# A change to a kernel

A Trainium2 kernel in Tile for eight cores. Each change is traced through the code before it is run; then its result is given, and at the end why.

## The inputs

From the reference program:

~~~python
kernel_name = 'mk_seq_postln_d1_jaxref_r4_11ae71'
~~~

The reference program's inputs, by name, type and shape, before any split over the cores:

~~~text
L0_attn_x: bfloat16 [4, 2048, 256]
L0_attn_wq: bfloat16 [256, 256]
L0_attn_bq: bfloat16 [256]
L0_attn_wk: bfloat16 [256, 256]
L0_attn_bk: bfloat16 [256]
L0_attn_wv: bfloat16 [256, 256]
L0_attn_bv: bfloat16 [256]
L0_attn_wo: bfloat16 [256, 256]
L0_attn_bo: bfloat16 [256]
L0_ffn_W_r: bfloat16 [256, 256]
L0_ffn_W_k: bfloat16 [256, 256]
L0_ffn_W_v: bfloat16 [256, 256]
L0_ffn_mu_r: bfloat16 [256]
L0_ffn_mu_k: bfloat16 [256]
~~~

## The kernel

This version passes the check below.

~~~python
import numpy as np
import ml_dtypes
import concourse.bass as bass
from concourse import mybir
from concourse.kernels.custom_comms.operand import get_peer_info
from concourse.libnrt import ArmIdentity
BF = mybir.dt.bfloat16
F32 = mybir.dt.float32
ALU = mybir.AluOpType
ACTF = mybir.ActivationFunctionType
SHIFT = 82.0
NW = 8
VD = 17
def input_shard_spec():
    return {"L0_attn_x": (("core_a", "core_b"), None, None)}
def _consts():
    inwin = np.zeros((128, 32), np.float32)
    for j in range(32):
        for g in range(32):
            if j // 4 == g // 4:
                inwin[j, g] = inwin[64 + j, g] = 1
    rmask = np.ones((128, 9 * 8), np.float32)
    for w in range(8):
        rmask[:, w * 8 + w] = 0
    p = np.arange(128)
    mE = ((p // 16) % 2 == 0).astype(np.float32)[:, None]
    blk = (p[:, None] // 16 == np.arange(8)[None, :]).astype(np.float32)
    parts = dict(blk=blk, ident=np.eye(128, dtype=np.float32), mE=mE, mO=1 - mE, inwin=inwin, rmask=rmask)
    off, cols, arrs = {}, 0, []
    for k, v in parts.items():
        off[k] = (cols, v.shape[1])
        cols += v.shape[1]
        arrs.append(v)
    sel = np.zeros((64, 1024), np.float32)
    for w in range(NW):
        for a in range(4):
            sel[w * 4 + a, w * 128 + 32 * a] = 1
        sel[32 + w, w * 128:(w + 1) * 128] = 1
    bf = ml_dtypes.bfloat16
    glob = np.arange(128) % 32 == 0
    mk = np.zeros((128, NW, 192), np.float32)
    mk[:, :, 0:128] = 1 + (glob[:, None] & glob[None, :])[:, None, :]
    for w in range(NW):
        mk[:, w, 128:] = glob[:, None]
        mk[:, w, 128 + 4 * w:132 + 4 * w] = 0
    return np.concatenate(arrs, 1).astype(bf), off, sel.astype(bf), mk.reshape(128, -1).astype(bf)
DUE0, PERIOD = 30.0, 2.6
ACTN = (7, 6, 5, 4, 3, 2)
VERBOSE = False
SEEDS = ()
RZ_MIN = 1e-34
RANGE = 1.6e8
class Sched:
    def __init__(self, psum):
        self.ops, self.by, self.psum, self.due = [], {}, psum, {}
    def op(self, name, engs, fn, deps=(), alloc=None, frees=None, ready=0.0, due=None):
        assert name not in self.by, name
        o = dict(name=name, engs=engs, fn=fn, deps=list(deps), alloc=alloc, frees=frees, ready=ready, due=due)
        self.ops.append(o)
        self.by[name] = o
    def run(self):
        order, pending = [], {o["name"]: o for o in self.ops}
        succ = {o["name"]: [] for o in self.ops}
        for o in self.ops:
            for d in o["deps"]:
                succ[d].append(o["name"])
        lst = {}
        def late(n):
            if n not in lst:
                o = self.by[n]
                t = 1e6 if o["due"] is None else o["due"]
                hop = 0.2 if "PE" in o["engs"] else 0.12
                for s in succ[n]:
                    t = min(t, late(s) - hop)
                lst[n] = t - min(o["engs"].values())
            return lst[n]
        for o in self.ops:
            late(o["name"])
        for sd in SEEDS:
            g = np.random.default_rng(sd)
            for i in g.integers(len(self.ops), size=8):
                lst[self.ops[i]["name"]] += 2.5 * g.standard_normal()
        users = {}
        for o in self.ops:
            if o["frees"]:
                users[o["frees"]] = users.get(o["frees"], 0) + 1
        bufs = {k: [0.0] * n for k, n in self.psum.items()}
        held, done, free_at, t = {}, {}, {}, 0.0
        engines = sorted({e for o in self.ops for e in o["engs"]})
        while pending:
            nxt, started = 1e9, False
            ready = []
            for o in pending.values():
                if any(d not in done for d in o["deps"]):
                    continue
                tr = max([o["ready"]] + [done[d][0] + (0.2 if done[d][1] == "PE" else 0.12) for d in o["deps"]])
                if o["alloc"]:
                    if not bufs[o["alloc"]]:
                        continue
                    tr = max(tr, min(bufs[o["alloc"]]) + 0.1)
                if tr > t + 1e-9:
                    nxt = min(nxt, tr)
                else:
                    ready.append(o)
            ready.sort(key=lambda o: lst[o["name"]])
            for o in ready:
                idle = [e for e in o["engs"] if free_at.get(e, 0.0) <= t + 1e-9]
                if not idle:
                    nxt = min(nxt, min(free_at[e] for e in o["engs"]))
                    continue
                if o["alloc"] and not (bufs[o["alloc"]] and min(bufs[o["alloc"]]) + 0.1 <= t + 1e-9):
                    continue
                e = min(idle, key=lambda e: o["engs"][e])
                quick = min(o["engs"], key=lambda e: max(free_at.get(e, 0.0), t) + o["engs"][e])
                if quick != e:
                    nxt = min(nxt, free_at[quick])
                    continue
                if e == "PE" and o["alloc"]:
                    o["gap"] = t - max(free_at.get(e, 0.0), min(bufs[o["alloc"]]) + 0.1)
                end = t + o["engs"][e]
                free_at[e] = end
                done[o["name"]] = (end, e)
                order.append((t, e, o))
                del pending[o["name"]]
                started = True
                if o["alloc"]:
                    b = min(bufs[o["alloc"]])
                    bufs[o["alloc"]].remove(b)
                    held[o["name"]] = [o["alloc"], users[o["name"]], 0.0]
                if o["frees"]:
                    f = held[o["frees"]]
                    f[1] -= 1
                    f[2] = max(f[2], end)
                    if f[1] == 0:
                        bufs[f[0]].append(f[2])
            if not started:
                assert nxt < 1e9, list(pending)[:5]
                t = nxt
        self.done = done
        self.span = max(v[0] for v in done.values())
        return order
def kernel(tc, ins, outs):
    nc = tc.nc
    out = outs[0]
    x = ins["L0_attn_x"].rearrange("b s c -> (b s) c")
    cpack, coff, sel_np, mk_np = _consts()
    cdram = nc.inline_tensor(cpack)
    seldram = nc.inline_tensor(sel_np)
    mkdram = nc.inline_tensor(mk_np)
    hsel_np = np.zeros((8, 8, 2), np.float32)
    for c in range(8):
        if c % 2 == 1:
            hsel_np[c, c - 1, :] = 1
    hsel_dram = nc.inline_tensor(hsel_np.astype(ml_dtypes.bfloat16).reshape(64, 2))
    with (
        tc.sbuf_pool(name="cst", bufs=1) as cst,
        tc.sbuf_pool(name="wk", bufs=3) as wk,
        tc.psum_pool(name="ps_s", bufs=1) as ps_s,
        tc.psum_pool(name="ps_m", bufs=4) as ps_m,
    ):
        T = {"warm": 0}
        mtile_last = [None]
        def mtile(shape, name, dt=F32):
            full = ps_m.tile([128, 512], dt, name=name, tag="m")
            for _ in range(T["warm"]):
                nc.tensor.matmul(full[:, 0:256], lhsT=ones[:, 0:128], rhs=ones[:], start=True, stop=True,
                                 skip_group_check=True)
            T["warm"] = 0
            mtile_last[0] = full
            n = int(np.prod(shape[1:]))
            v = full[0:shape[0], 0:n]
            if len(shape) == 3:
                v = v.rearrange("p (a b) -> p a b", a=shape[1])
            elif len(shape) == 4:
                v = v.rearrange("p (a b c) -> p a b c", a=shape[1], b=shape[2])
            return v
        C = cst.tile([128, cpack.shape[1]], BF, name="C")
        nc.scalar.dma_start(out=C[:], in_=cdram[:, :])
        def cc_(k):
            o, n = coff[k]
            return C[:, o:o + n]
        ident = cc_("ident")
        wnat = {k: cst.tile([128, 2, 256], BF, name="n_" + k) for k in ["wq", "wk", "wv", "wo", "W_r", "W_k", "W_v"]}
        def wload(eng, k):
            src = ins["L0_attn_" + k] if k[0] == "w" else ins["L0_ffn_" + k]
            eng.dma_start(out=wnat[k][:], in_=src.rearrange("(h p) c -> p h c", p=128))
        wload(nc.scalar, "wq")
        wload(nc.scalar, "wk")
        nshift = cst.tile([128, 1], F32, name="nshift")
        nc.vector.memset(nshift[:], -SHIFT)
        nhalf = cst.tile([128, 1], F32, name="nhalf")
        nc.vector.memset(nhalf[:], -0.5)
        scr = cst.tile([128, 1], F32, name="scr")
        nc.scalar.activation(scr[:], nshift[:], ACTF.Exp)
        ones = cst.tile([128, 256], BF, name="ones")
        nc.vector.memset(ones[:], 1.0)
        BR = cst.tile([128, 2, 256], BF, name="BR")
        nc.gpsimd.memset(BR[:], 0.0)
        nc.gpsimd.dma_start(out=BR[0:1, 1, :], in_=ins["L0_attn_bk"][None, :])
        nc.gpsimd.dma_start(out=BR[0:1, 0, :], in_=ins["L0_attn_bq"][None, :])
        BR2 = cst.tile([128, 4, 256], BF, name="BR2")
        nc.vector.memset(BR2[:], 0.0)
        pid = nc.sync.partition_id()
        own = (pid % 2) * 1024
        oth = 1024 - (pid % 2) * 1024
        xo = cst.tile([128, NW, 256], BF, name="xo")
        xt_ = cst.tile([128, NW, 256], BF, name="xt_")
        xg = cst.tile([64, 256], BF, name="xg")
        hsel = cst.tile([8, 2], BF, name="hsel")
        SEL = cst.tile([128, 1024], BF, name="SEL")
        def xload(w0, n):
            nc.sync.dma_start(
                out=xo[:, w0:w0 + n, :],
                in_=x[bass.ds(own + 128 * w0, 128 * n), :].rearrange("(w p) c -> p w c", p=128))
        xload(6, 2)
        xload(4, 2)
        wload(nc.sync, "wv")
        nc.sync.dma_start(out=xg[0:32, :], in_=x[bass.ds(own, 1024), :].rearrange("(g s) c -> g s c", s=32)[:, 0, :])
        nc.sync.dma_start(out=xg[32:64, :], in_=x[bass.ds(oth, 1024), :].rearrange("(g s) c -> g s c", s=32)[:, 0, :])
        xload(0, 4)
        nc.sync.dma_start(out=xt_[:], in_=x[bass.ds(oth, 1024), :].rearrange("(w p) c -> p w c", p=128))
        nc.sync.dma_start(out=SEL[0:64, :], in_=seldram[:, :])
        for i, k in enumerate(["L0_ffn_mu_r", "L0_ffn_mu_k", "L0_attn_bv", "L0_attn_bo"]):
            nc.sync.dma_start(out=BR2[0:1, i, :], in_=ins[k][None, :])
        wload(nc.sync, "wo")
        wload(nc.sync, "W_k")
        wload(nc.sync, "W_r")
        wload(nc.sync, "W_v")
        nc.sync.dma_start(out=hsel[:], in_=hsel_dram[bass.ds(pid * 8, 8), :])
        mEf = cst.tile([128, 2], F32, name="mEf")
        o0 = coff["mE"][0]
        nc.vector.tensor_copy(mEf[:], C[:, o0:o0 + 2])
        v17 = cst.tile([128, NW, 16, VD], BF, name="v17")
        nc.vector.memset(v17[:, :, :, 16:17], 1.0)
        vg = cst.tile([128, 16, VD], BF, name="vg")
        nc.gpsimd.memset(vg[:, :, 16:17], 1.0)
        FIX = cst.tile([128, 16, VD], BF, name="FIX")
        nc.vector.memset(FIX[:], 0.0)
        e0 = float(np.exp(-SHIFT))
        nc.vector.memset(FIX[32:40, :, 16:17], 1920.0 * e0)
        nc.gpsimd.memset(SEL[64:128, :], 0.0)
        BP = cst.tile([128, 256], BF, name="BP")
        nc.vector.memset(BP[:], 0.0)
        def copy(eng, dst, src):
            if eng == "ACT":
                nc.scalar.copy(dst, src)
            else:
                nc.vector.tensor_copy(dst, src)
        def scaled(eng, dst, src, col):
            if eng == "ACT":
                nc.scalar.activation(dst, src, ACTF.Copy, scale=col)
            else:
                nc.vector.tensor_scalar(dst, src, col, None, ALU.mult)
        S = Sched({"m": 4, "s": 1})
        op = S.op
        EV512 = {"ACT": 0.478, "DVE": 0.598}
        EVP512 = {"ACT": 0.571, "DVE": 0.658}
        EV256 = {"ACT": 0.264, "DVE": 0.331}
        EVP256 = {"ACT": 0.357, "DVE": 0.391}
        def ev(name, src, dst, dur=EV512, deps=()):
            op(name, dur, lambda e: copy(e, dst, T[src][:]), [src, *deps], frees=src)
        WT = {k: cst.tile([128, 2, 256], BF, name="T_" + k)
              for k in ("wq", "wk", "wv", "wo", "W_k", "W_r", "W_kA", "W_kB", "W_rA", "W_rB", "W_v")}
        def wtrans(k, ready):
            def f(e):
                if k == "wq":
                    T["warm"] = 9
                pt = T["t_" + k] = mtile([128, 2, 256], "wt")
                for kc in range(2):
                    for oh in range(2):
                        nc.tensor.matmul(pt[:, kc, oh * 128:(oh + 1) * 128],
                                         lhsT=wnat[k][:, oh, kc * 128:(kc + 1) * 128], rhs=ident,
                                         start=True, stop=True)
            op("t_" + k, {"PE": 0.27 if k != "wq" else 0.43}, f, alloc="m", ready=ready)
        for k, rdy in (("wq", 2.7), ("wk", 3.2), ("wv", 5.0), ("wo", 8.5)):
            wtrans(k, rdy)
            ev("T_" + k, "t_" + k, WT[k][:])
        def mu_cols(e):
            pvc = T["muc"] = mtile([128, 8], "pvc")
            for i in range(3):
                for hf in range(2):
                    nc.tensor.matmul(pvc[:, 2 * i + hf:2 * i + hf + 1], lhsT=BR2[:, i, hf * 128:(hf + 1) * 128],
                                     rhs=ident[:, 0:1], start=True, stop=True)
        muc = cst.tile([128, 2, 2, 2], F32, name="muc")
        bvc = cst.tile([128, 2], BF, name="bvc")
        def mu_ev(e):
            pvc = T["muc"]
            nc.vector.tensor_copy(muc[:, 0].rearrange("p a b -> p (a b)"), pvc[:, 0:4])
            nc.vector.tensor_scalar(muc[:, 1].rearrange("p a b -> p (a b)"), pvc[:, 0:4], -1.0, 1.0,
                                    ALU.mult, ALU.add)
            nc.vector.tensor_copy(bvc[:], pvc[:, 4:6])
        op("muc", {"PE": 0.3}, mu_cols, alloc="m", ready=8.0)
        op("muE", {"DVE": 0.3}, mu_ev, ["muc"], frees="muc")
        def bias_out(e):
            pbp = T["pbp"] = mtile([1, 256], "pbp")
            for kc in range(2):
                nc.tensor.matmul(pbp[:], lhsT=bvc[:, kc:kc + 1], rhs=WT["wo"][:, kc, :], start=(kc == 0), stop=False)
            nc.tensor.matmul(pbp[:], lhsT=ident[:, 0:1], rhs=BR2[:, 3, :], start=False, stop=True)
        op("pbp", {"PE": 0.5}, bias_out, ["muE", "T_wo"], alloc="m")
        ev("BP", "pbp", BP[0:1, :], EV256)
        for k, mi, rdy in (("W_k", 1, 9.0), ("W_r", 0, 9.5)):
            wtrans(k, rdy)
            ev("T_" + k, "t_" + k, WT[k][:])
            for ab, n in ((0, "A"), (1, "B")):
                for kc in range(2):
                    op(f"T_{k}{n}{kc}", {"DVE": 0.2, "Pool": 0.89, "ACT": 0.36},
                       lambda e, k=k, n=n, kc=kc, ab=ab, mi=mi: scaled(
                           "ACT", WT[k + n][:, kc, :], WT[k][:, kc, :], muc[:, ab, mi, kc:kc + 1])
                       if e == "ACT" else (nc.gpsimd if e == "Pool" else nc.vector).tensor_scalar(
                           WT[k + n][:, kc, :], WT[k][:, kc, :], muc[:, ab, mi, kc:kc + 1], None, ALU.mult),
                       ["T_" + k, "muE"])
        wtrans("W_v", 10.0)
        op("T_W_v", EV512, lambda e: (
            nc.scalar.activation(WT["W_v"][:], T["t_W_v"][:], ACTF.Copy, scale=0.5) if e == "ACT" else
            nc.vector.tensor_scalar(WT["W_v"][:], T["t_W_v"][:], 0.5, None, ALU.mult)), ["t_W_v"], frees="t_W_v")
        KD = [f"T_W_k{n}{kc}" for n in "AB" for kc in range(2)]
        RD = [f"T_W_r{n}{kc}" for n in "AB" for kc in range(2)]
        okall = cst.tile([128, 131], F32, name="okall")
        WSQ = [cst.tile([128, 2, 256], BF, name=f"wsq{i}") for i in range(2)]
        R16 = cst.tile([128, 2, 8], BF, name="R16")
        Amx = cst.tile([128, 1], F32, name="Amx")
        BL = coff["blk"][0]
        def square(name, dst, src, deps, n=512, pool=False):
            engs = {"Pool": 0.1 + 0.0021 * n, "DVE": 0.08 + 0.00053 * n}
            if pool:
                del engs["DVE"]
            op(name, engs, lambda e: (
                nc.gpsimd if e == "Pool" else nc.vector).tensor_tensor(dst, src, src, ALU.mult), deps)
        BSQ = cst.tile([128, 2, 256], BF, name="BSQ")
        op("bsq", {"Pool": 1.2, "DVE": 0.35}, lambda e: (nc.gpsimd if e == "Pool" else nc.vector).tensor_tensor(BSQ[:], BR[:], BR[:], ALU.mult), [], ready=4.6)
        square("wsq", WSQ[0][:], WT["wq"][:], ["T_wq"], pool=True)
        square("wsk", WSQ[1][:], WT["wk"][:], ["T_wk"])
        def w_norm(e):
            p = T["wn"] = mtile([128, 2, 2], "wn")
            T["wnA"] = mtile_last[0][:, 256:272]
            for i in range(2):
                for t in range(2):
                    oc = slice(t * 128, t * 128 + 128)
                    for kc in range(2):
                        nc.tensor.matmul(p[:, i, t:t + 1], lhsT=WSQ[i][:, kc, oc], rhs=ones[:, 0:1], start=(kc == 0),
                                         stop=False)
                    nc.tensor.matmul(p[:, i, t:t + 1], lhsT=BSQ[:, i, oc], rhs=ones[:, 0:1], start=False, stop=True)
        op("wn", {"PE": 0.33}, w_norm, ["wsq", "wsk", "bsq"], alloc="m", ready=5.0)
        def w_prod(e):
            for t in range(2):
                nc.vector.tensor_scalar(R16[:, t, :], C[:, BL:BL + 8], T["wn"][:, 0, t:t + 1], T["wn"][:, 1, t:t + 1],
                                        ALU.mult, ALU.mult)
        op("wp", {"DVE": 0.38}, w_prod, ["wn"], frees="wn")
        op("wA", {"PE": 0.1}, lambda e: nc.tensor.matmul(
            T["wnA"], lhsT=ones[:, 0:128], rhs=R16[:].rearrange("p a b -> p (a b)"), start=True, stop=True), ["wp"])
        op("wM", {"DVE": 0.1}, lambda e: nc.vector.tensor_reduce(Amx[:], T["wnA"], axis=mybir.AxisListType.X,
                                                                 op=ALU.max), ["wA"], frees="wn")
        def gate(b, deps, parts):
            n = len(parts)
            badt = cst.tile([128, 4], BF, name=f"badt{b}")
            def norms(e):
                p = T[f"gn{b}"] = mtile([128, 8], "gn")
                for i, q in enumerate(parts):
                    for kc in range(2):
                        nc.tensor.matmul(p[:, i:i + 1], lhsT=q(kc), rhs=ones[:, 0:1], start=(kc == 0), stop=(kc == 1))
            op(f"gn{b}", {"PE": 0.06 * n}, norms, deps, alloc="m")
            n2 = cst.tile([128, 4], F32, name=f"n2{b}")
            def nsq(e):
                nc.vector.tensor_scalar(n2[:, 0:n], T[f"gn{b}"][:, 0:n], 256.0, None, ALU.max)
                nc.vector.tensor_tensor(n2[:, 0:n], n2[:, 0:n], n2[:, 0:n], ALU.mult)
            op(f"ga{b}", {"DVE": 0.27}, nsq, [f"gn{b}"], frees=f"gn{b}")
            op(f"gb{b}", {"DVE": 0.1}, lambda e: nc.vector.tensor_scalar(
                badt[:, 0:n], n2[:, 0:n], Amx[:], RANGE, ALU.mult, ALU.is_gt), [f"ga{b}", "wM"])
            def count(e):
                for i in range(n):
                    nc.tensor.matmul(T[f"gn{b}"][:, 4:5], lhsT=ones[:, 0:128], rhs=badt[:, i:i + 1], start=(i == 0),
                                     stop=(i == n - 1))
            op(f"gc{b}", {"PE": 0.06 * n}, count, [f"gb{b}"])
            op(f"gt{b}", {"DVE": 0.1}, lambda e: nc.vector.tensor_scalar(
                okall[:, 128 + b:129 + b], T[f"gn{b}"][:, 4:5], 0.5, 0.25, ALU.is_lt, ALU.mult), [f"gc{b}"],
               frees=f"gn{b}")
            if b:
                op(f"gm{b}", {"DVE": 0.1}, lambda e: nc.vector.tensor_scalar(
                    mEg[b][:], mEf[:], okall[:, 128 + b:129 + b], 4.0, ALU.mult, ALU.mult), [f"gt{b}"])
        mEg = [mEf, cst.tile([128, 2], F32, name="mE1"), cst.tile([128, 2], F32, name="mE2")]
        SCL = {3: 0, 2: 1, 1: 2, 0: 2}
        xsq = cst.tile([128, 2, 1024], BF, name="xsq")
        gsq = cst.tile([128, 2, 128], BF, name="gsq")
        xT = cst.tile([128, 2, 1024], BF, name="xT")
        qT = cst.tile([128, 2, 1024], BF, name="qT")
        kM = [cst.tile([128, 2, 1024], BF, name="kE"), cst.tile([128, 2, 1024], BF, name="kO")]
        kF = cst.tile([128, 2, 1024], BF, name="kF")
        def proj(key, wname, bi, rhs_of, n):
            p = T[key] = mtile([128, 2, n], "pp")
            for t in range(2):
                for kc in range(2):
                    nc.tensor.matmul(p[:, t, :], lhsT=WT[wname][:, kc, t * 128:(t + 1) * 128], rhs=rhs_of(kc),
                                     start=(kc == 0), stop=(kc == 1))
        bcol = cst.tile([128, 4], F32, name="bcol")
        def b_cols(e):
            p = T["bc"] = mtile([128, 4], "bc")
            for i in range(2):
                for t in range(2):
                    nc.tensor.matmul(p[:, 2 * i + t:2 * i + t + 1], lhsT=BR[:, i, t * 128:(t + 1) * 128],
                                     rhs=ident[:, 0:1], start=True, stop=True)
        op("bc", {"PE": 0.12}, b_cols, alloc="m", ready=4.5)
        op("BC", {"DVE": 0.07}, lambda e: nc.vector.tensor_copy(bcol[:], T["bc"]), ["bc"], frees="bc")
        def evb(name, src, dst, bi, dur):
            def f(e):
                for t in range(2):
                    col = bcol[:, 2 * bi + t:2 * bi + t + 1]
                    if e == "ACT":
                        nc.scalar.activation(dst[:, t], T[src][:, t], ACTF.Identity, bias=col)
                    else:
                        nc.vector.tensor_scalar(dst[:, t], T[src][:, t], col, None, ALU.add)
            op(name, dur, f, [src, "BC"], frees=src)
        EVB = {"ACT": 0.72, "DVE": 0.78}
        for pc, rdy in ((3, 3.6), (2, 4.1), (1, 6.0), (0, 6.0)):
            tk = slice(pc * 256, pc * 256 + 256)
            def xtr(e, pc=pc):
                pt = T[f"x{pc}"] = mtile([128, 2, 256], "xt")
                for i in range(2):
                    for kc in range(2):
                        nc.tensor.matmul(pt[:, kc, i * 128:(i + 1) * 128],
                                         lhsT=xo[:, 2 * pc + i, kc * 128:(kc + 1) * 128], rhs=ident,
                                         start=True, stop=True)
            op(f"x{pc}", {"PE": 0.36}, xtr, alloc="m", ready=rdy)
            ev(f"X{pc}", f"x{pc}", xT[:, :, tk])
            square(f"xs{pc}", xsq[:, :, tk], xT[:, :, tk], [f"X{pc}"], pool=pc < 3)
            op(f"q{pc}", {"PE": 0.5}, lambda e, pc=pc, tk=tk: proj(f"q{pc}", "wq", 0, lambda kc: xT[:, kc, tk], 256),
               [f"X{pc}", "T_wq"], alloc="m", ready=4.5)
            evb(f"Q{pc}", f"q{pc}", qT[:, :, tk], 0, EVB)
            op(f"k{pc}", {"PE": 0.5}, lambda e, pc=pc, tk=tk: proj(f"k{pc}", "wk", 1, lambda kc: xT[:, kc, tk], 256),
               [f"X{pc}", "T_wk"], alloc="m", ready=4.5)
            evb(f"KF{pc}", f"k{pc}", kF[:, :, tk], 1, EVB)
            for i in range(2):
                op(f"K{pc}{i}", {"DVE": 0.26, "Pool": 1.53}, lambda e, pc=pc, tk=tk, i=i: (
                    nc.gpsimd if e == "Pool" else nc.vector).tensor_scalar(
                        kM[i][:, :, tk], kF[:, :, tk], mEg[SCL[pc]][:, i:i + 1], None, ALU.mult),
                   [f"KF{pc}"] + ([f"gm{SCL[pc]}"] if pc != 3 else []))
            def pv(e, pc=pc):
                p = T[f"v{pc}"] = mtile([128, 2, 16, 16], "pv")
                for i in range(2):
                    w = pc * 2 + i
                    for kc in range(2):
                        nc.tensor.matmul(p[:, i], lhsT=xT[:, kc, w * 128:(w + 1) * 128], rhs=WT["wv"][:, kc, :],
                                         start=(kc == 0), stop=(kc == 1))
            op(f"v{pc}", {"PE": 0.46}, pv, [f"X{pc}", "T_wv"], alloc="m")
            ev(f"V{pc}", f"v{pc}", v17[:, 2 * pc:2 * pc + 2, :, 0:16])
        xgT = cst.tile([128, 2, 2, 64], BF, name="xgT")
        kgM = [cst.tile([128, 2, 64], BF, name="kgE"), cst.tile([128, 2, 64], BF, name="kgO")]
        qg = cst.tile([128, 2, 32], BF, name="qg")
        TB = cst.tile([128, 2, 2, 4, 32], F32, name="TB")
        EB = cst.tile([128, 2, 2, 4, 32], F32, name="EB")
        DG = cst.tile([128, 2, 4, 32], BF, name="DG")
        xrT = cst.tile([128, 2, 8], BF, name="xrT")
        def g_x(e):
            pg = T["gx"] = mtile([128, 4, 64], "pg")
            for kc in range(2):
                for d in range(2):
                    nc.tensor.matmul(pg[:, 2 * kc + d, :], lhsT=xg[:, kc * 128:(kc + 1) * 128],
                                     rhs=ident[0:64, 0:64], start=True, stop=True)
        SM = {"ACT": 0.25, "DVE": 0.2}
        op("gx", {"PE": 0.25}, g_x, alloc="m", ready=5.3)
        op("GX", EV256, lambda e: copy(e, xgT[:].rearrange("p a b c -> p (a b) c"), T["gx"][:]), ["gx"], frees="gx")
        square("gs_", gsq[:], xgT[:].rearrange("p a b c -> p a (b c)"), ["GX"], 256, pool=True)
        def tokens(w):
            return lambda kc: xsq[:, kc, w * 128:w * 128 + 128]
        gate(0, ["xs3"], [tokens(7), tokens(6)])
        gate(1, ["xs2", "gs_"], [tokens(5), tokens(4), lambda kc: gsq[:, kc, :]])
        gate(2, ["xs1", "xs0"], [tokens(w) for w in (3, 2, 1, 0)])
        op("gk", {"PE": 0.25}, lambda e: proj("gk", "wk", 1, lambda kc: xgT[:, kc, 0, :], 64), ["GX", "T_wk"], alloc="m")
        kgF = cst.tile([128, 2, 64], BF, name="kgF")
        evb("GKF", "gk", kgF, 1, {"ACT": 0.25, "DVE": 0.3})
        for i in range(2):
            op(f"GK{i}", {"DVE": 0.1, "Pool": 0.4}, lambda e, i=i: (nc.gpsimd if e == "Pool" else nc.vector).tensor_scalar(
                kgM[i][:], kgF[:], mEf[:, i:i + 1], None, ALU.mult), ["GKF"])
        op("gq", {"PE": 0.2}, lambda e: proj("gq", "wq", 0, lambda kc: xgT[:, kc, 0, 0:32], 32), ["GX", "T_wq"],
           alloc="m")
        evb("GQ", "gq", qg, 0, {"ACT": 0.2, "DVE": 0.25})
        def g_v(e):
            p = T["gv"] = mtile([128, 16, 16], "pgv")
            for kc in range(2):
                nc.tensor.matmul(p[:], lhsT=xgT[:, kc].rearrange("p a b -> p (a b)"), rhs=WT["wv"][:, kc, :],
                                 start=(kc == 0), stop=(kc == 1))
        op("gv", {"PE": 0.37}, g_v, ["GX", "T_wv"], alloc="m")
        ev("GV", "gv", vg[:, :, 0:16], EV256)
        oi = coff["inwin"][0]
        inw = C[:, oi:oi + 32].unsqueeze(1).unsqueeze(1).to_broadcast([128, 2, 4, 32])
        def g_s(jj):
            def f(e):
                sg = T[f"gs{jj}"] = mtile([128, 4, 32], "sg")
                for c in range(2):
                    for t in range(2):
                        for e2 in range(2):
                            j = 2 * c + jj
                            nc.tensor.matmul(
                                sg[64 * c:64 * c + 64, 2 * t + e2, :],
                                lhsT=kgM[e2][32 * j:32 * j + 32, t, :],
                                rhs=qg[32 * j:32 * j + 32, t, :], start=True, stop=True)
            def tb(e):
                nc.vector.tensor_tensor(TB[:, 1, jj], T[f"gs{jj}"], inw[:, 0], ALU.mult)
                nc.vector.tensor_tensor(TB[:, 0, jj], T[f"gs{jj}"], TB[:, 1, jj], ALU.add)
            op(f"gs{jj}", {"PE": 0.3}, f, ["GQ", "GK0", "GK1"], alloc="m")
            op(f"gtb{jj}", {"DVE": 0.45}, tb, [f"gs{jj}"], frees=f"gs{jj}")
        g_s(0)
        g_s(1)
        op("ge", {"ACT": 0.71}, lambda e: nc.scalar.activation(EB[:], TB[:], ACTF.Exp, bias=nshift[:], scale=okall[:, 129:130]),
           ["gtb0", "gtb1", "gt1"])
        op("gd", {"DVE": 0.35, "Pool": 0.65}, lambda e: (nc.gpsimd if e == "Pool" else nc.vector).tensor_tensor(
            DG[:].rearrange("p a b c -> p (a b c)"), EB[:, 0].rearrange("p a b c -> p (a b c)"),
            EB[:, 1].rearrange("p a b c -> p (a b c)"), ALU.subtract), ["ge"])
        def g_o(c):
            def f(e):
                OG = T[f"go{c}"] = mtile([128, 8 * VD], "OG")
                for t in range(2):
                    for e2 in range(2):
                        for jj in range(2):
                            h = 8 * t + 2 * (2 * c + jj) + e2
                            k = (2 * t + jj) * 2 + e2
                            nc.tensor.matmul(OG[0:32, k * VD:(k + 1) * VD], lhsT=DG[64 * c:64 * c + 64, jj, 2 * t + e2, :],
                                             rhs=vg[64 * c:64 * c + 64, h, :], start=True, stop=True)
            op(f"go{c}", {"PE": 0.28}, f, ["gd", "GV"], alloc="m")
            op(f"GO{c}", {"ACT": 0.2, "DVE": 0.2}, lambda e: copy(
                e, FIX[0:32].rearrange("p (t c a) d -> p c t a d", t=2, c=2)[:, c],
                T[f"go{c}"][0:32, :].rearrange("p (t a d) -> p t a d", t=2, a=4)), [f"go{c}"], frees=f"go{c}")
        g_o(0)
        g_o(1)
        def r_x(kc):
            def f(e):
                if kc == 0:
                    T["rx"] = mtile([128, 2, 8], "pr")
                ro = coff["rmask"][0]
                for i in range(16):
                    src = xo if i < 8 else xt_
                    ri = ro + 8 * min(i, 8)
                    nc.tensor.matmul(T["rx"][:, kc, :], lhsT=src[:, i % 8, kc * 128:(kc + 1) * 128], rhs=C[:, ri:ri + 8],
                                     start=(i == 0), stop=(i == 15))
            return f
        op("rx", {"PE": 0.45}, r_x(0), alloc="m", ready=8.0)
        op("rxb", {"PE": 0.45}, r_x(1), ["rx"])
        ev("RX", "rx", xrT[:], SM, ["rxb"])
        def r_v(e):
            p = T["rv"] = mtile([128, 16, 16], "pr3")
            for kc in range(2):
                nc.tensor.matmul(p[32:40], lhsT=xrT[:, kc, :], rhs=WT["wv"][:, kc, :], start=(kc == 0), stop=(kc == 1))
        op("rv", {"PE": 0.4}, r_v, ["RX", "T_wv"], alloc="m")
        op("RV", EV256, lambda e: (
            nc.scalar.activation(FIX[32:40, :, 0:16], T["rv"][32:40], ACTF.Copy, scale=e0) if e == "ACT" else
            nc.vector.tensor_scalar(FIX[32:40, :, 0:16], T["rv"][32:40], e0, None, ALU.mult)), ["rv"], frees="rv")
        RZ = cst.tile([128, NW, 16], F32, name="RZ")
        hT = cst.tile([128, 2, 1025], BF, name="hT")
        hs = [cst.tile([128, 256], BF, name=f"h{w}") for w in range(NW)]
        mine = cst.tile([128, NW, 256], BF, name="mine")
        every = cst.tile([128, 7, NW, 256], BF, name="every")
        hall = cst.tile([8, 256], BF, name="hall")
        def wtile(key, shape, dt, bufs=5):
            T[key] = wk.tile(shape, dt, name=key.rstrip("0123456789_"),
                             bufs=8 if np.prod(shape[1:]) <= 16 else bufs)
            return T[key]
        def layernorm(tag, w, src_op, src, dst, deps, frees=None, due=None, normdur=0.452):
            def stats(e):
                nc.vector.bn_stats(wtile(f"st{tag}{w}", [128, 6], F32)[:], src())
            def aggr(e):
                nc.vector.bn_aggr(wtile(f"mv{tag}{w}", [128, 2], F32)[:], T[f"st{tag}{w}"][:])
                mv = T[f"mv{tag}{w}"]
                nc.vector.tensor_scalar(mv[:, 1:2], mv[:, 1:2], 1e-5, None, ALU.add)
            def rstd(e):
                rs = wtile(f"rs{tag}{w}", [128, 1], F32)
                nc.gpsimd.tensor_tensor(rs[:], T[f"mv{tag}{w}"][:, 1:2], nhalf[:], ALU.pow)
            def nbias(e):
                nc.gpsimd.tensor_scalar(wtile(f"nb{tag}{w}", [128, 1], F32)[:], T[f"mv{tag}{w}"][:, 0:1],
                                        T[f"rs{tag}{w}"][:], -1.0, ALU.mult, ALU.mult)
            def norm(e):
                if e == "ACT":
                    nc.scalar.activation(dst, src(), ACTF.Identity, bias=T[f"nb{tag}{w}"][:], scale=T[f"rs{tag}{w}"][:])
                    return
                (nc.gpsimd if e == "Pool" else nc.vector).tensor_scalar(dst, src(), T[f"mv{tag}{w}"][:, 0:1], T[f"rs{tag}{w}"][:], ALU.subtract,
                                        ALU.mult)
            op(f"st{tag}{w}", {"DVE": 0.331}, stats, [src_op, *deps])
            op(f"mv{tag}{w}", {"DVE": 0.21}, aggr, [f"st{tag}{w}"])
            op(f"rs{tag}{w}", {"Pool": 0.52}, rstd, [f"mv{tag}{w}"])
            if tag == "a" and w in ACTN:
                op(f"nb{tag}{w}", {"Pool": 0.25}, nbias, [f"rs{tag}{w}"])
                op(f"nm{tag}{w}", {"ACT": 0.45}, norm, [f"nb{tag}{w}"], frees=frees, due=due)
            else:
                op(f"nm{tag}{w}", {"DVE": normdur} if tag == "a" else {"DVE": normdur, "Pool": 0.95}, norm, [f"rs{tag}{w}"], frees=frees, due=due)
        pa_of = {}
        for k in range(128):
            a = ArmIdentity(k, n=128)
            pa_of[a.logical] = a.pa
        def send(w, cc):
            for arm in tc.SwitchCoreId([mybir.EngineType.Pool], n=128):
                base, rank = arm.logical - arm.logical % 8, arm.logical % 8
                root = pa_of[base]
                if rank:
                    to = get_peer_info(arm.pa, root)
                    cc.remote_dma(every[:, rank - 1, w, :], mine[:, w, :], remote_sem=cc.sems[w], pid=to.peer_pid,
                                  routing_id=to.peer_routing_id, dma_engine_mask=to.peer_dma_mask)
                else:
                    n = sum(get_peer_info(pa_of[base + r], root).peer_dma_mask.bit_count() for r in range(1, 8))
                    cc.wait_inc(cc.sems[w], n, acquire=[every[:, :, w, :]])
        def window(w, cc):
            pc = w // 2
            tok = slice(w * 128, w * 128 + 128)
            def sA(e):
                s = T[f"s{w}"] = ps_s.tile([128, 4, 4, 128], F32, name="s", tag="s")
                for t in range(2):
                    for e2 in range(2):
                        for j in range(4):
                            nc.tensor.matmul(s[:, j, 2 * t + e2, :], lhsT=kM[e2][32 * j:32 * j + 32, t, tok],
                                             rhs=qT[32 * j:32 * j + 32, t, tok], start=True, stop=True)
            op(f"s{w}", {"PE": 0.4}, sA, [f"Q{pc}", f"K{pc}0", f"K{pc}1"], alloc="s")
            for c in range(2):
                def sX(e, c=c):
                    P = wtile(f"P{w}_{c}", [128, 2, 4, 128], BF, 6)
                    nc.scalar.activation(P[:], T[f"s{w}"][:, 2 * c:2 * c + 2], ACTF.Exp, bias=nshift[:],
                                         scale=okall[:, 128:129] if pc == 3 else 0.25)
                op(f"e{w}_{c}", {"ACT": 1.09 if pc == 3 else 1.0}, sX, [f"s{w}"] + (["gt0"] if pc == 3 else []), frees=f"s{w}")
                def sP(e, c=c):
                    if c == 0:
                        T[f"o{w}"] = mtile([128, 16, VD], "o")
                    o, P = T[f"o{w}"], T[f"P{w}_{c}"]
                    for jj in range(2):
                        for t in range(2):
                            for e2 in range(2):
                                h = 8 * t + 2 * (2 * c + jj) + e2
                                nc.tensor.matmul(o[:, h, :], lhsT=P[:, jj, 2 * t + e2, :], rhs=v17[:, w, h, :],
                                                 start=(c == 0 and jj == 0 and t == 0 and e2 == 0), stop=False,
                                                 skip_group_check=True)
                if c == 0:
                    op(f"o{w}", {"PE": 0.22}, sP, [f"e{w}_0", f"e{w}_1", f"V{pc}"], alloc="m")
                else:
                    op(f"o{w}b", {"PE": 0.2}, sP, [f"e{w}_1", f"o{w}"])
            op(f"of{w}", {"PE": 0.15}, lambda e: nc.tensor.matmul(
                T[f"o{w}"][:], lhsT=SEL[:, tok], rhs=FIX[:], start=False, stop=True, skip_group_check=True),
               [f"o{w}b", "GO0", "GO1", "RV"])
            op(f"rz{w}", {"DVE": 0.165}, lambda e: nc.vector.reciprocal(RZ[:, w, :], T[f"o{w}"][:, :, 16]), [f"of{w}"])
            op(f"on{w}", {"DVE": 0.335}, lambda e: nc.vector.tensor_tensor(
                wtile(f"on{w}", [128, 16, 16], BF)[:], T[f"o{w}"][:, :, 0:16],
                RZ[:, w, :].unsqueeze(2).to_broadcast([128, 16, 16]), ALU.mult), [f"rz{w}"], frees=f"o{w}")
            def sT(e):
                onf = T[f"on{w}"][:].rearrange("p h d -> p (h d)")
                pt = T[f"a{w}"] = mtile([128, 2, 128], "onT")
                for kc in range(2):
                    nc.tensor.matmul(pt[:, kc, :], lhsT=onf[:, kc * 128:(kc + 1) * 128], rhs=ident, start=True,
                                     stop=True)
            op(f"a{w}", {"PE": 0.15}, sT, [f"on{w}"], alloc="m")
            op(f"A{w}", EV256, lambda e: copy(e, wtile(f"onT{w}", [128, 2, 128], BF)[:], T[f"a{w}"][:]), [f"a{w}"],
               frees=f"a{w}")
            def sY(e):
                y = T[f"y{w}"] = mtile([128, 256], "y")
                nc.tensor.matmul(y[:], lhsT=ident, rhs=xo[:, w, :], start=True, stop=False)
                nc.tensor.matmul(y[:], lhsT=ones[:, 0:128], rhs=BP[:], start=False, stop=False)
                for t in range(2):
                    nc.tensor.matmul(y[:], lhsT=T[f"onT{w}"][:, t, :], rhs=WT["wo"][:, t, :], start=False,
                                     stop=(t == 1))
            op(f"y{w}", {"PE": 0.52}, sY, [f"A{w}", "T_wo", "BP"], alloc="m")
            layernorm("a", w, f"y{w}", lambda: T[f"y{w}"][:], hs[w][:], [], frees=f"y{w}")
            def sH(e):
                ph = T[f"p{w}"] = mtile([128, 2, 128], "ph")
                for kc in range(2):
                    nc.tensor.matmul(ph[:, kc, :], lhsT=hs[w][:, kc * 128:(kc + 1) * 128], rhs=ident, start=True,
                                     stop=True)
            op(f"p{w}", {"PE": 0.15}, sH, [f"nma{w}"], alloc="m")
            ev(f"H{w}", f"p{w}", hT[:, :, 1 + w * 128:129 + w * 128], EV256)
            if w == 7:
                op("halo", {"Pool": 0.3}, lambda e: cc.remote_dma_broadcast_einops(
                    hall[:], hs[7][127:128, :], remote_sem=cc.sems[8], repeat="R p c -> S (R p) c"), ["nma7"])
            prev = f"H{w - 1}" if w else "HH"
            cur = slice(1 + w * 128, 129 + w * 128)
            prv = slice(w * 128, 128 + w * 128)
            def sK(e):
                pk = T[f"g{w}"] = mtile([128, 2, 128], "pk")
                for m in range(2):
                    n = 0
                    for sl, wt in ((cur, "W_kA"), (prv, "W_kB")):
                        for kc in range(2):
                            nc.tensor.matmul(pk[:, m, :], lhsT=WT[wt][:, kc, m * 128:(m + 1) * 128],
                                             rhs=hT[:, kc, sl], start=(n == 0), stop=(n == 3))
                            n += 1
            def sR(e):
                r = T[f"r{w}"] = mtile([128, 256], "r")
                n = 0
                for sl, wt in ((cur, "W_rA"), (prv, "W_rB")):
                    for kc in range(2):
                        nc.tensor.matmul(r[:], lhsT=hT[:, kc, sl], rhs=WT[wt][:, kc, :], start=(n == 0), stop=(n == 3))
                        n += 1
            op(f"g{w}", {"PE": 0.53}, sK, [f"H{w}", prev, *KD], alloc="m")
            def sRelu(e):
                kr = wtile(f"kr{w}", [128, 2, 128], BF)
                if e == "ACT":
                    nc.scalar.activation(kr[:], T[f"g{w}"][:], ACTF.Relu)
                else:
                    nc.vector.tensor_scalar(kr[:], T[f"g{w}"][:], 0.0, None, ALU.max)
            op(f"G{w}", EV256, sRelu, [f"g{w}"], frees=f"g{w}")
            op(f"k2{w}", {"Pool": 0.62, "DVE": 0.25, "ACT": 0.27}, lambda e: nc.scalar.activation(
                wtile(f"kk{w}", [128, 2, 128], BF)[:], T[f"kr{w}"][:], ACTF.Square) if e == "ACT" else (
                    nc.gpsimd if e == "Pool" else nc.vector).tensor_tensor(
                wtile(f"kk{w}", [128, 2, 128], BF)[:], T[f"kr{w}"][:], T[f"kr{w}"][:], ALU.mult), [f"G{w}"])
            op(f"r{w}", {"PE": 0.53}, sR, [f"H{w}", prev, *RD], alloc="m")
            op(f"th{w}", {"ACT": 0.264}, lambda e: nc.scalar.activation(
                wtile(f"th{w}", [128, 256], BF)[:], T[f"r{w}"][:], ACTF.Tanh, scale=0.5), [f"r{w}"], frees=f"r{w}")
            def sV(e):
                vv = T[f"vv{w}"] = mtile([128, 256], "vv")
                for m in range(2):
                    nc.tensor.matmul(vv[:], lhsT=T[f"kk{w}"][:, m, :], rhs=WT["W_v"][:, m, :], start=(m == 0),
                                     stop=(m == 1))
            op(f"vv{w}", {"PE": 0.25}, sV, [f"k2{w}", "T_W_v"], alloc="m")
            op(f"u{w}", {"DVE": 0.35}, lambda e: nc.vector.scalar_tensor_tensor(
                wtile(f"u{w}", [128, 256], F32)[:], T[f"th{w}"][:], 1.0, T[f"vv{w}"][:], ALU.add, ALU.mult),
               [f"vv{w}", f"th{w}"], frees=f"vv{w}")
            def sZ(e):
                eng = nc.gpsimd if e == "Pool" else nc.vector
                eng.tensor_tensor(wtile(f"z{w}", [128, 256], F32)[:], T[f"u{w}"][:], hs[w][:], ALU.add)
            op(f"z{w}", {"Pool": 0.62, "DVE": 0.33}, sZ, [f"u{w}"])
            layernorm("b", w, f"z{w}", lambda: T[f"z{w}"][:], mine[:, w, :], [], normdur=0.323)
            op(f"sd{w}", {"Pool": 0.9}, lambda e: send(w, cc), [f"nmb{w}"], due=DUE0 + PERIOD * (7 - w))
        bad = cst.tile([128, 1], BF, name="bad")
        okm = cst.tile([128, 1], F32, name="okm")
        flag = cst.tile([1, 16], F32, name="flag")
        fall = cst.tile([1, 8, 16], F32, name="fall")
        fmax = cst.tile([1, 1], F32, name="fmax")
        fint = cst.tile([1, 1], mybir.dt.int32, name="fint")
        def f_ok(e):
            nc.vector.tensor_scalar(okall[:, 0:128], RZ[:].rearrange("p w h -> p (w h)"), RZ_MIN, None, ALU.is_ge)
            nc.vector.tensor_reduce(okm[:], okall[:], axis=mybir.AxisListType.X, op=ALU.min)
            nc.vector.tensor_scalar(bad[:], okm[:], 0.1, None, ALU.is_lt)
        def f_cnt(e):
            p = T["fl"] = mtile([1, 16], "fl")
            nc.tensor.matmul(p[:], lhsT=bad[:], rhs=ones[:, 0:16], start=True, stop=True)
        op("flo", {"DVE": 0.5}, f_ok, [])
        op("fl", {"PE": 0.15}, f_cnt, ["flo"], alloc="m")
        op("FL", {"DVE": 0.1, "ACT": 0.15}, lambda e: copy(e, flag[:], T["fl"][:]), ["fl"], frees="fl")
        groups = [list(range(8))]
        with tc.collective(replica_groups=groups, shared_outs=[every[:], hall[:], fall[:]], sems=10) as cc:
            op("flb", {"Pool": 0.3}, lambda e: cc.remote_dma_broadcast_einops(
                fall[:], flag[:], remote_sem=cc.sems[9], repeat="R p c -> S p R c"), ["FL"],
               due=DUE0 + PERIOD * 6)
            def f_in(e):
                cc.wait_inc(cc.sems[9], 16, acquire=[fall[:]])
                nc.vector.tensor_reduce(fmax[:], fall[:].rearrange("p r c -> p (r c)"), axis=mybir.AxisListType.X,
                                        op=ALU.max)
                nc.vector.tensor_copy(fint[:], fmax[:])
            op("fli", {"DVE": 0.3}, f_in, ["flb"], ready=1.0)
            for w in range(7, -1, -1):
                window(w, cc)
            def halo_in(e):
                cc.wait_inc(cc.sems[8], 16, acquire=[hall[:]])
                phl = T["hh"] = mtile([128, 2], "phl")
                for kc in range(2):
                    nc.tensor.matmul(phl[:, kc:kc + 1], lhsT=hall[:, kc * 128:(kc + 1) * 128], rhs=hsel[:, 0:1],
                                     start=True, stop=True)
            op("hh", {"PE": 0.3}, halo_in, ["H1"], alloc="m")
            ev("HH", "hh", hT[:, :, 0], SM)
            S.by["flo"]["deps"] = [f"rz{w}" for w in range(NW)]
            S.by["fli"]["deps"] = ["flb", "stb0"]
            order = S.run()
            if VERBOSE:
                for t, e, o in order:
                    print("%.2f %s %s" % (t, e, o["name"]))
                print("span", S.span)
            with tc.manual_schedule():
                for t, e, o in order:
                    T["warm"] = max(0, int((o.get("gap", 0.0) - 0.2) / 0.11)) if 4.5 < t < 60 else 0
                    if o["name"] in ("gs0", "gs1", "gv"):
                        T["warm"] += 1
                    o["fn"](e)
                ov = out.rearrange("b s c -> (b s) c").rearrange("(r w p) c -> w p r c", r=8, w=NW)
                for w in sorted(range(NW), key=lambda w: S.done[f"sd{w}"]):
                    for arm in tc.SwitchCoreId([mybir.EngineType.SP], n=128):
                        if arm.logical % 8 == 0:
                            nc.sync.dma_start(out=ov[w][:, 0, :], in_=mine[:, w, :])
                            nc.sync.dma_start(out=ov[w][:, 1:8, :], in_=every[:, :, w, :])
        every2 = cst.tile([128, 8, NW, 256], BF, name="every2")
        hall2 = cst.tile([8, 256], BF, name="hall2")
        fv = nc.values_load(fint[0:1, 0:1], min_val=0, max_val=128 * 8)
        with tc.If(fv > 0):
            T["warm"] = 0
            def again(*names):
                for n in names:
                    o = S.by[n]
                    o["fn"]("DVE" if "DVE" in o["engs"] else next(iter(o["engs"])))
            mk = cst.tile([128, NW, 192], BF, name="mk")
            nc.sync.dma_start(out=mk[:].rearrange("p w k -> p (w k)"), in_=mkdram[:, :])
            RS = cst.tile([128, 16, VD], BF, name="RS")
            nc.vector.memset(RS[:], 0.0)
            nc.vector.memset(RS[32:40, :, 16:17], 1920.0)
            for pc in range(3):
                again(f"k{pc}")
                again(f"KF{pc}")
                tk = slice(pc * 256, pc * 256 + 256)
                for i in range(2):
                    scaled("DVE", kM[i][:, :, tk], kF[:, :, tk], mEf[:, i:i + 1])
            again("rv")
            nc.vector.tensor_copy(RS[32:40, :, 0:16], T["rv"][32:40])
            for w in range(7, -1, -1):
                tok = slice(w * 128, w * 128 + 128)
                E0 = wk.tile([128, 16], F32, name="E0")
                o = mtile([128, 16, VD], "o")
                for h in range(16):
                    t, j, e2 = h // 8, (h % 8) // 2, h % 2
                    rows = slice(32 * j, 32 * j + 32)
                    s2 = mtile([128, 192], "s2")
                    nc.tensor.matmul(s2[:, 0:128], lhsT=qT[rows, t, tok], rhs=kM[e2][rows, t, tok], start=True,
                                     stop=True)
                    nc.tensor.matmul(s2[:, 128:192], lhsT=qT[rows, t, tok], rhs=kgM[e2][rows, t, :], start=True,
                                     stop=True)
                    sm = wk.tile([128, 192], F32, name="sm")
                    nc.vector.tensor_tensor(sm[:], s2[:], mk[:, w, :], ALU.mult)
                    nm = wk.tile([128, 1], F32, name="nm")
                    nc.vector.tensor_reduce(nm[:], sm[:], axis=mybir.AxisListType.X, op=ALU.max)
                    nc.vector.tensor_scalar(nm[:], nm[:], 0.0, -0.25, ALU.max, ALU.mult)
                    pf = wk.tile([128, 192], F32, name="pf")
                    nc.scalar.activation(pf[:], sm[:], ACTF.Exp, bias=nm[:], scale=0.25)
                    nc.scalar.activation(E0[:, h:h + 1], nm[:], ACTF.Exp)
                    pb = wk.tile([128, 192], BF, name="pb")
                    nc.vector.tensor_copy(pb[:, 0:128], pf[:, 0:128])
                    nc.vector.tensor_scalar(pb[:, 128:192], pf[:, 128:192], E0[:, h:h + 1], None, ALU.subtract)
                    pt = mtile([128, 2, 128], "pt")
                    nc.tensor.matmul(pt[:, 0, :], lhsT=pb[:, 0:128], rhs=ident, start=True, stop=True)
                    nc.tensor.matmul(pt[0:64, 1, :], lhsT=pb[:, 128:192], rhs=ident, start=True, stop=True)
                    pT = wk.tile([128, 2, 128], BF, name="pT")
                    nc.vector.tensor_copy(pT[:, 0, :], pt[:, 0, :])
                    nc.vector.tensor_copy(pT[0:64, 1, :], pt[0:64, 1, :])
                    nc.tensor.matmul(o[:, h, :], lhsT=pT[:, 0, :], rhs=v17[:, w, h, :], start=True, stop=False)
                    nc.tensor.matmul(o[:, h, :], lhsT=pT[0:64, 1, :], rhs=vg[0:64, h, :], start=False, stop=True)
                rb = mtile([128, 16, VD], "rb")
                nc.tensor.matmul(rb[:], lhsT=SEL[:, tok], rhs=RS[:], start=True, stop=True)
                tr = wk.tile([128, 16, VD], F32, name="tr")
                nc.vector.tensor_tensor(tr[:], rb[:], E0[:].unsqueeze(2).to_broadcast([128, 16, VD]), ALU.mult)
                to = wk.tile([128, 16, VD], F32, name="to")
                nc.vector.tensor_tensor(to[:], o[:], tr[:], ALU.add)
                rz = wk.tile([128, 16], F32, name="rzz")
                nc.vector.reciprocal(rz[:], to[:, :, 16])
                nc.vector.tensor_tensor(wtile(f"on{w}", [128, 16, 16], BF)[:], to[:, :, 0:16],
                                        rz[:].unsqueeze(2).to_broadcast([128, 16, 16]), ALU.mult)
                again(f"a{w}", f"A{w}", f"y{w}", f"sta{w}", f"mva{w}", f"rsa{w}", *([f"nba{w}"] if w in ACTN else []),
                      f"nma{w}", f"p{w}", f"H{w}")
            with tc.collective(replica_groups=groups, shared_outs=[every2[:], hall2[:]], sems=2) as c2:
                n2 = c2.remote_dma_broadcast_einops(hall2[:], hs[7][127:128, :], remote_sem=c2.sems[0],
                                                    repeat="R p c -> S (R p) c")
                c2.wait_inc(c2.sems[0], n2, acquire=[hall2[:]])
                ph2 = mtile([128, 2], "phl")
                for kc in range(2):
                    nc.tensor.matmul(ph2[:, kc:kc + 1], lhsT=hall2[:, kc * 128:(kc + 1) * 128], rhs=hsel[:, 0:1],
                                     start=True, stop=True)
                nc.vector.tensor_copy(hT[:, :, 0], ph2[:])
                for w in range(7, -1, -1):
                    again(f"g{w}", f"G{w}", f"k2{w}", f"r{w}", f"th{w}", f"vv{w}", f"u{w}", f"z{w}", f"stb{w}",
                          f"mvb{w}", f"rsb{w}", f"nmb{w}")
                n2 = c2.remote_dma_broadcast_einops(every2[:], mine[:], remote_sem=c2.sems[1],
                                                    repeat="R p w c -> S p R w c")
                c2.wait_inc(c2.sems[1], n2, acquire=[every2[:]])
            for w in range(8):
                nc.sync.dma_start(out=ov[w], in_=every2[:, :, w, :])
~~~

## The check

Each version is built for the chip and then run in the instruction-level simulator with its race detector on. The run must end, and the outputs must be finite and agree with the reference within bounds. A version can fail by a data race, a semaphore race, a deadlock, NaN or inf, wrong values, a read of memory that it has not written, or a refusal by the build. The simulator fills memory that was never written with NaN and refuses most reads of bytes that still belong to an earlier tile. Tile gives a tile its slot at its first write; tiles of one tag take their slots in the order in which the code first writes them, while other ready work may be reordered; a deadlock over slots is found when the kernel is built.

## Change 1, to the kernel above

~~~diff
--- before.py
+++ after.py
@@ -746,7 +746,7 @@
                 for kc in range(2):
                     nc.tensor.matmul(phl[:, kc:kc + 1], lhsT=hall[:, kc * 128:(kc + 1) * 128], rhs=hsel[:, 0:1],
                                      start=True, stop=True)
-            op("hh", {"PE": 0.3}, halo_in, ["H1"], alloc="m")
+            op("hh", {"PE": 0.3}, halo_in, ["H1", "halo"], alloc="m")
             ev("HH", "hh", hT[:, :, 0], SM)
             S.by["flo"]["deps"] = [f"rz{w}" for w in range(NW)]
             S.by["fli"]["deps"] = ["flb", "stb0"]
~~~

### Trace

1. The diff has one hunk. The dependency list of op "hh" goes from `["H1"]` to `["H1", "halo"]`. The op body, its engine (PE), its "m" PSUM allocation, `hall`, `cc.sems[8]` and `hsel` are textually unchanged. Only what comes from `S.run()`, above all the emission order, can differ.

2. Is the name resolvable? `succ[d].append(o["name"])` needs "halo" as a key. `if w == 7: op("halo", {"Pool": 0.3}, ...)` registers it in `window(7, cc)`. The loop `for w in range(7, -1, -1)` ends before `op("hh", ...)`, and `S.run()` comes later still. No KeyError.

3. Does the graph gain a cycle? "halo" depends on "nma7", whose chain is rsa7, mva7, sta7, y7, A7, a7, on7, rz7, of7, then attention inputs. None of these names "hh" or "HH". Only g0 and r0 take `prev = "HH"`, since window 0 has no left neighbour. H1 comes from p1 and nma1, which are also free of HH. `late()` ends, and the assertion `nxt < 1e9` is not endangered by this edge.

4. What happens to priorities? "halo" formerly had no successor and no due time, so its `late` was 1e6 - 0.3. Now it is bounded by hh. sd0 is due at 30 + 2.6*7 = 48.2; going back through sd0 (0.9), nmb0, rsb0, mvb0, stb0, z0, u0, vv0, k20, G0, g0, HH and hh with hops gives about 41 to 42 for hh. halo lands near 41. sd7 is due at 30, so its chain still ranks ahead. halo can move before late-window Pool work, by 0.3 of a slot. Its earliest position is still after nma7, which writes `hs[7]`.

5. Does the remote wait still match its increments? Each core issues one broadcast with `remote_sem=cc.sems[8]`, and PE runs `cc.wait_inc(cc.sems[8], 16, acquire=[hall[:]])` once. No sender or count is added. sems[0..7] serve the window sends and sems[9] the flag, so index 8 has no other user. The new edge adds no semaphore operation; it only places the send before the wait in emission order.

6. Can the cores wait in a ring? On the rank 0 core, `cc.wait_inc(cc.sems[w], n, ...)` sits on Pool inside each send. If halo follows sd7 there, Pool waits for peers' sd7. Peers' sd7 needs H7 and H6 through g7 and r7, not hh. The same holds for w down to 1: `prev` is H{w-1}. Only sd0 needs HH. The graph now has halo before hh before HH before g0 before sd0, so halo is always emitted ahead of the sd0 wait. PE reaches the hh wait after H1 is emitted; peers' halos need only window 7 work and Pool waits of w >= 1. Could a Pool wait of w = 1 ahead of halo need PE work behind hh? halo precedes hh in every core's identical order, so work for any send ahead of halo is also emitted ahead of hh. That closes the ring.

7. Does the flag path interlock? flb waits for FL, flo and all rz; fli waits for flb and stb0. stb0 lies behind hh, and halo behind none of them but rz7. Peers' flb does not depend on fli. The DVE wait can be met.

8. Could PSUM slots deadlock under a new order? The scheduler removes a buffer at alloc and appends it only when `f[1] == 0`, so at most four "m" tiles and one "s" tile are live at any emission point. HH still frees hh. The count holds for any order that it emits.

9. Could wk slots deadlock? They are not modelled: 5 for wide tiles, 6 for P, 8 for small ones. The small tags sta, mva, rsa and nba have at most eight windows, so they fit. P dies at o{w}b, well upstream of halo for windows near 7. th, kr, kk, u and z are consumed within their own chains, and only window 0 is gated by hh. A shift of about 0.3 does not stack six windows of one tag. The exact order cannot be formed by hand, so a small residue remains.

10. Warm matmuls: `o["gap"]` may change the count. They write `full[:, 0:256]` of a fresh tile before its real matmuls, whose first writes use start=True, so a different count leaves values alone. `ones` is set by a memset.

11. Data: the halo send reads `hs[7][127:128, :]` after nma7. The later rewrite of `hs[7]` is inside `tc.If`, after the first collective. `hall` is read only after the acquire.

12. No fault emerges. The riskiest access is the PE read of `hall`, closed by `cc.wait_inc(cc.sems[8], 16, acquire=[hall[:]])`, with its send now forced ahead of it. The forecast is a pass, with a slight chance that the reshuffled order meets an unmodelled wk limit.

Verdict before the run: it passes the check (chance of passing: 93 in 100).

### Result

The version passed the check.

## Why change 1 passed

A near version deadlocked:

~~~text
concourse.bass_interp.DeadlockException: Deadlock detected!
 Core 0 deadlocked waiting for Sem109 (collective_8_88), sem=0 is_ge 16 in instruction I-15928
 Core 0 deadlocked waiting for Sem117 (PE_88), sem=634 is_ge 636 in instruction I-1688
~~~

From that version to this one:

~~~diff
--- before.py
+++ after.py
@@ -48,21 +48,5 @@
 ACTN = (7, 6, 5, 4, 3, 2)
 VERBOSE = False
-ORDER = (
-    "sta1 of4 muE of5 mva5 g7 gx V3 on3 o6 t_W_v Q2 halo t_wq K20 T_wk X2 vv5 T_W_v x3 A7 rz6 nmb7 RV "
-    "nba7 gn1 on0 r4 nma3 K21 nmb3 a3 ga1 sta5 Q3 th6 sd2 muc T_wv rsb1 nma2 BC GK1 gs_ th7 wA z4 nma6 H0 "
-    "Q0 GX GO0 o0 nmb0 e1_0 th5 rz5 stb0 a5 ga0 e4_0 mvb7 s6 rsa6 sta0 T_W_kA0 gb0 nba2 o7 wp u7 ga2 of7 "
-    "e6_1 gb1 s2 rxb x1 xs3 vv3 gn2 A2 rz1 g3 mvb2 wn A6 nmb2 y5 th1 vv1 T_W_k rz4 k26 e3_0 V2 bsq u4 KF0 "
-    "go1 stb3 y7 T_W_rB1 gt0 e4_1 y4 A4 k2 on5 e2_0 Q1 z7 KF2 on1 GK0 z5 gc2 e0_1 u2 sta4 nmb1 y0 k20 gq "
-    "RX gs0 gv T_wo on6 s5 e5_0 sta7 of1 G7 mva2 gt1 gm2 A5 o4 a6 G4 a4 g5 wsq wsk go0 o4b e1_1 s3 flb g1 "
-    "gn0 GQ gc0 nba4 K11 x0 fl o7b p0 K01 e2_1 r3 o2b G6 mva4 y3 rsa3 FL nmb5 sd3 on2 T_W_kB1 xs1 nba5 "
-    "gb2 v2 gs1 ge rsa5 e7_1 X3 r7 o2 rsa1 K10 on7 GO1 T_wq rz7 K00 H5 y6 rsb6 on4 of2 rv y1 mvb0 H4 sta2 "
-    "k24 sta3 mva7 mva1 q2 mva6 k22 of0 rsb7 x2 rsa0 sd0 a2 t_wk nmb6 s1 th2 o1 pbp rsa7 a1 G3 nma4 th0 "
-    "o0b nmb4 o3 k27 nba6 V0 H1 sd7 rz0 s4 t_W_k th3 gc1 u6 gk T_W_kA1 t_wo H2 T_W_rA1 vv4 H7 V1 of6 e6_0 "
-    "gtb0 o5 KF1 vv7 A0 k3 T_W_rA0 u5 k23 q3 rz2 A1 nba3 BP X1 rsb4 vv2 rsa2 mvb4 e5_1 rz3 T_W_kB0 th4 H3 "
-    "rsb2 e0_0 gd o1b q1 z0 p4 stb7 nma0 bc nma5 stb4 GV A3 sd4 s0 gt2 a7 u0 G5 stb2 T_W_r xs2 vv0 k21 g2 "
-    "rx HH a0 nma1 g6 v3 G2 rsa4 o3b fli r5 gm1 xs0 sta6 mva0 g4 r2 p1 p3 rsb5 flo sd6 e3_1 rsb0 stb5 X0 "
-    "y2 rsb3 k25 sd5 p7 o5b mvb6 v1 t_W_r t_wv wM GKF mva3 k1 k0 mvb1 mvb5 u1 u3 o6b T_W_rB0 z1 sd1 hh "
-    "K30 e7_0 KF3 G0 z2 r1 H6 r6 g0 p5 r0 v0 q0 mvb3 z6 vv6 stb6 K31 stb1 nma7 z3 G1 gtb1 p2 of3 s7 p6 "
-).split()
+SEEDS = ()
 RZ_MIN = 1e-34
 RANGE = 1.6e8
@@ -93,5 +77,8 @@
         for o in self.ops:
             late(o["name"])
-        lst = {n: i for i, n in enumerate(ORDER)}
+        for sd in SEEDS:
+            g = np.random.default_rng(sd)
+            for i in g.integers(len(self.ops), size=8):
+                lst[self.ops[i]["name"]] += 2.5 * g.standard_normal()
         users = {}
         for o in self.ops:
@@ -760,5 +747,5 @@
                     nc.tensor.matmul(phl[:, kc:kc + 1], lhsT=hall[:, kc * 128:(kc + 1) * 128], rhs=hsel[:, 0:1],
                                      start=True, stop=True)
-            op("hh", {"PE": 0.3}, halo_in, ["H1"], alloc="m")
+            op("hh", {"PE": 0.3}, halo_in, ["H1", "halo"], alloc="m")
             ev("HH", "hh", hT[:, :, 0], SM)
             S.by["flo"]["deps"] = [f"rz{w}" for w in range(NW)]
~~~

The weak point is the halo exchange. `halo_in` declares 16 counts on `cc.sems[8]`. That declaration executes nothing; the PE matmuls reading `hall` wait for the counts. Each of eight cores adds 2, this core's own push included, and that push reads `hs[7]`, so it needs `nma7`, hence `s7`, `o7`, `a7`, `y7` on PE. The emitted list is kept by `tc.manual_schedule()`. PE work of window 7 placed behind the `hall` readers can therefore never run, on any core.

The near version had only `["H1"]` for `hh`, and `ORDER` ranked `hh` before `nma7` and `s7`. Its message, `collective_8_88` at 0 of 16, shows no core's push arrived, which fits that cycle. The second wait, `PE_88` at 634 of 636, is likely an instruction needing the blocked matmuls themselves; the message does not name the pair.

Here `["H1", "halo"]` makes `S.run()` emit `halo`, and through its deps all of window 7 up to `nma7`, before `hh`. The kernel before the change had no such edge. Its `late()` ranks, set by `due=DUE0 + PERIOD * (7 - w)`, favoured window 7's chain up to `nma7` but not `halo` itself, so its order was safe only as the simulated schedule happened to fall, not by a dependency. The rule comes from the code and the tool's semantics of the declared wait.

On a chip. No chip run of this version is shown, and a pass in the simulator leaves that open.

The trace in hindsight. The forecast was right, and step 6 decides it: `halo` is always emitted ahead of `hh`. Its argument carries false waits, though.
Step 3, "whose chain is rsa7, mva7": 7 is in `ACTN`, so `nba7` stands between `rsa7` and `nma7`.
Step 5, "PE runs `cc.wait_inc(cc.sems[8], 16": nothing runs there; the matmuls reading `hall` wait. 8 senders times 2 does give 16.
Step 6, "Pool waits for peers' sd7": the call in `send` holds no engine; its `acquire` covers `every[:, :, w, :]`, read later by SP DMAs.
Step 4 recounts well: `hh` 41.76, `halo` 41.34.
Step 9 rested on a guess about wk slots; the pass settles that and step 10's warm counts for this order.

To carry over. When a hand-made scheduler orders a kernel with a cross-core exchange, check that the op reading the received buffer depends on the local send, because priorities alone can put the send's own prerequisites behind that reader on an in-order engine.
